# A change to a kernel

A Trainium2 kernel in raw Bass. Each change is traced through the code before it is run; then its result is given, and at the end why.

## The inputs

From the reference program:

~~~python
kernel_name = 'mk_decoder_postln_d2_seqx_r4_30f02d'
~~~

The reference program's inputs, by name, type and shape:

~~~text
x: float32 [8, 256, 512]
ctx_2048: float32 [8, 256, 512]
L0_attn_Wq: float32 [512, 512]
L0_attn_bq: float32 [512]
L0_attn_Wk: float32 [512, 512]
L0_attn_bk: float32 [512]
L0_attn_Wv: float32 [512, 512]
L0_attn_bv: float32 [512]
L0_attn_Wo: float32 [512, 512]
L0_attn_bo: float32 [512]
L0_attn_Wi: float32 [512, 1]
L0_attn_bi: float32 [1]
L0_xattn_time_decay: float32 [512]
L0_xattn_time_first: float32 [512]
L0_ffn_gate_w: float32 [16, 512]
L0_ffn_gate_up_packed: int32 [16, 64, 768]
L0_ffn_gate_up_scales: float32 [16, 4, 768]
L0_ffn_down_packed: int32 [16, 48, 512]
L0_ffn_down_scales: float32 [16, 3, 512]
L0_ffn_shared_gate_up_packed: int32 [64, 768]
L0_ffn_shared_gate_up_scales: float32 [4, 768]
L0_ffn_shared_down_packed: int32 [48, 512]
L0_ffn_shared_down_scales: float32 [3, 512]
L1_attn_Wqkv: float32 [1536, 512]
L1_attn_bqkv: float32 [1536]
L1_attn_Wout: float32 [512, 512]
L1_attn_bout: float32 [512]
L1_xattn_Wq: float32 [512, 512]
L1_xattn_Wk: float32 [512, 512]
L1_xattn_Wv: float32 [512, 512]
L1_ffn_gate_up_packed: int32 [2816, 64]
L1_ffn_gate_up_scales: float16 [4, 2816]
L1_ffn_down_packed: int32 [512, 176]
L1_ffn_down_scales: float16 [11, 512]
~~~

## The kernel

This version passes the check below. Parts that the changes do not touch are left out, as marked.

~~~python
from contextlib import ExitStack
import numpy as np
import concourse.bass as bass
from concourse import mybir
F32 = mybir.dt.float32
F32R = mybir.dt.float32r
F16 = mybir.dt.float16
BF16 = mybir.dt.bfloat16
F8 = mybir.dt.float8e4
I32 = mybir.dt.int32
ALU = mybir.AluOpType
ACT = mybir.ActivationFunctionType
AX = mybir.AxisListType
P = 128
B, S, D = 8, 256, 512
T = B * S
C = D // P
# ... lines 18 to 20 left out
H0, HD0 = 16, 32
KEEP = min(max(1, int(S * 0.2)), S - 1)
MIN_TOKENS = 32
SLOTS = 64
# ... lines 25 to 72 left out
class Chain:
    def __init__(self, eng, sem, base=0):
        self.eng, self.sem, self.base, self.n = eng, sem, base, 0
    def __call__(self, ins):
        self.n += 1
        ins.then_inc(self.sem, 1)
        self.eng.wait_ge(self.sem, self.base + self.n)
# ... lines 80 to 83 left out
def layer_norm(nc, g, src, dst, layer, out_dram=None):
    with ExitStack() as ctx:
        def sb(name, shape, dt=F32):
            return ctx.enter_context(nc.sbuf_tensor(f"{name}_n{layer}", shape, dt))
# ... lines 88 to 99 left out
        def _(pe):
            def mean(t):
                if t >= 2:
                    pe.wait_ge(centred_ready, base + t - 1)
                for c in range(C):
                    mm = pe.matmul(mean_ps[t % 2][:, :], g.const("mean"), tile(src, t)[:, c, :],
# ... lines 106 to 121 left out
        def _(dve):
            def centre(t):
# ... lines 124 to 126 left out
                dve.tensor_tensor(centred[t % 2][:, :, :], tile(src, t), bc(mean_ps[t % 2][:, :], 1, [P, C, TT]),
                                  ALU.subtract).then_inc(centred_ready, 1)
            centre(0)
            for t in range(NT):
# ... lines 131 to 133 left out
                dve.tensor_tensor(tile(dst, t), centred[t % 2][:, :, :], bc(rs[t % 2][:, :], 1, [P, C, TT]),
# ... lines 135 to 153 left out
        def _(sp):
            sp.wait_ge(normed, base + NT)
            if out_dram is not None:
                sp.dma_start(out_dram, dst[:, :, :]).then_inc(g.stored, 16)
                sp.wait_ge(g.stored, g.stored_base + 16)
def sparse_select(nc, g, a):
    with ExitStack() as ctx:
        def sb(name, shape, dt=F32):
            return ctx.enter_context(nc.sbuf_tensor("s_" + name, shape, dt))
        def sem(name):
            return ctx.enter_context(nc.semaphore("s_" + name))
# ... lines 165 to 181 left out
        row_ps = [ctx.enter_context(nc.psum_tensor(f"s_row{i}", [P, 512], F32)) for i in range(2)]
        xsel_ps = [ctx.enter_context(nc.psum_tensor(f"s_xs{i}", [P, 512], F32)) for i in range(2)]
        loaded, weights, wib_ready = sem("loaded"), sem("weights"), sem("wib_ready")
# ... lines 185 to 191 left out
        def _(sp):
# ... lines 193 to 196 left out
            for t in range(NT):
                sp.dma_start(g.xt[:, :, t * TT:(t + 1) * TT], a["xt"][:, :, t * TT:(t + 1) * TT]).then_inc(loaded, 16)
            for dst, src in ((wk[:, :, :], a["wk0"]), (wv[:, :, :], a["wv0"]), (bk[:, :], a["bk0"]), (bv[:, :], a["bv0"])):
                sp.dma_start(dst, src).then_inc(weights, 16)
            with sp.Fori(0, B // 2) as i:
                for u in range(2):
                    sp.wait_ge(gathered, 2 * i + u + 1)
                    sp.dma_start(xtok[u][:, :, :], a["xtok"][:, bass.ds(4 * i + 2 * u, 2), :]).then_inc(tok_loaded[u], 16)
# ... lines 205 to 209 left out
        def _(act):
# ... lines 211 to 214 left out
            with act.Fori(0, B // 2) as i:
                for u in range(2):
                    act.wait_ge(gathered, 2 * i + u + 3)
                    act.activation(xsel[:, :, bass.ds(2 * i + u, 1), :],
                                   xsel_ps[u][:, :].rearrange("p (c o s) -> p c o s", c=C, o=1),
                                   ACT.Copy).then_inc(xsel_copied, 1)
        @block.vector
        def _(dve):
# ... lines 223 to 228 left out
            step(dve.tensor_reduce(own[:, :], sel[:, :, :], AX.X, ALU.add))
# ... lines 230 to 236 left out
            dve.tensor_reduce(n_ge, ge[:, :, :, :].rearrange("p b q j -> p (b q) j"), AX.X, ALU.add)
            step(dve.tensor_reduce(n_gt, gt[:, :, :, :].rearrange("p b q j -> p (b q) j"), AX.X, ALU.add))
# ... lines 239 to 242 left out
            step(dve.tensor_reduce(ties, ge[:, :, :, :].rearrange("p b q j -> p (b q) j"), AX.X, ALU.add))
            step(dve.tensor_tensor(ties, ties, n_gt, ALU.add))
# ... lines 245 to 255 left out
            dve.wait_ge(weights, 64)
            dve.wait_ge(zeroed, 2)
            for m in range(C):
                dve.wait_ge(row_done, 3 + m)
                ps = row_ps[m % 2][:, :].rearrange("p (b s) -> p b s", b=B)
                for j in range(4):
                    r = slice(32 * j, 32 * j + 32)
                    last = dve.scalar_tensor_tensor(g.keys[r, m, :, j * SLOTS:(j + 1) * SLOTS], valid[r, :, 0:SLOTS],
                                                    bk[r, m:m + 1], ps[r, :, :], ALU.mult, ALU.add)
                last.then_inc(row_used, 1)
            for b in range(B):
                dve.wait_ge(row_done, 3 + C + b)
                ps = row_ps[b % 2][:, :].rearrange("p (n two d) -> p n two d", two=2, d=HD0)
                for u in range(2):
                    r = slice(64 * u, 64 * u + 64)
                    last = dve.tensor_copy(g.values[r, b, :, 32 * u:32 * u + 32], ps[r, :, u, :])
                last.then_inc(row_used, 1)
        @block.tensor
        def _(pe):
            pe.wait_ge(wib_ready, 1)
            for t in range(NT):
                for c in range(C):
                    mm = pe.matmul(imp_ps[:, t * TT:(t + 1) * TT], wib[:, c, :], g.xt[:, c, t * TT:(t + 1) * TT],
                                   start=c == 0, stop=c == C - 1)
                mm.then_inc(imp_done, 1)
            pe.wait_ge(sel_ready, 1)
            sel_v = sel[:, :, :].rearrange("p (b q) s -> p b q s", q=2)
            for n in range(2):
                for q in range(2):
                    mm = pe.matmul(row_ps[n][:, :], g.const("ones"), sel_v[:, 4 * n:4 * n + 4, q, :],
                                   start=q == 0, stop=q == 1)
                mm.then_inc(row_done, 1)
            pe.sem_inc(gathered, 2)
            pe.sem_inc(xsel_copied, 2)
            with pe.Fori(0, B // 2) as i:
                for u in range(2):
                    pe.wait_ge(tok_loaded[u], 16 * i + 16)
                    pe.wait_ge(xsel_copied, 2 * i + u + 1)
                    for c in range(C):
                        for q in range(2):
                            mm = pe.matmul(xsel_ps[u][:, c * P:(c + 1) * P], xtok[u][:, q, c * P:(c + 1) * P],
                                           sel[:, bass.ds(4 * i + 2 * u + q, 1), :], start=q == 0, stop=q == 1)
                    mm.then_inc(gathered, 1)
            pe.wait_ge(xsel_copied, B + 2)
            pe.wait_ge(weights, 64)
            for m in range(C):
                pe.wait_ge(row_used, m + 1)
                for c in range(C):
                    mm = pe.matmul(row_ps[m % 2][:, :], wk[:, c, m * P:(m + 1) * P], xsel[:, c, :, 0:SLOTS],
                                   start=c == 0, stop=c == C - 1)
                mm.then_inc(row_done, 1)
            for b in range(B):
                pe.wait_ge(row_used, C + b + 1)
                for c in range(C):
                    pe.matmul(row_ps[b % 2][:, :], xsel[:, c, b, :], wv[:, c, :], start=c == 0, stop=False)
                pe.matmul(row_ps[b % 2][:, :], valid[0:1, b, :], bv[:, :], start=False, stop=True).then_inc(row_done, 1)
def sparse_attention(nc, g, a):
    scale = HD0 ** -0.5
    with ExitStack() as ctx:
        def sb(name, shape, dt=F32):
            return ctx.enter_context(nc.sbuf_tensor("a0_" + name, shape, dt))
        def sem(name):
            return ctx.enter_context(nc.semaphore("a0_" + name))
        def ps(name, shape):
            return ctx.enter_context(nc.psum_tensor("a0_" + name, shape, F32))
        wq = sb("wq", [P, C, D])
        wo = sb("wo", [P, C, D])
        bq = sb("bq", [P, C])
        bo = sb("bo", [P, C])
        q_sb = sb("q", [P, C, S])
        v_sb = sb("v", [P, H0 // 2, 64])
        e_sb = [sb(f"e{i}", [P, H0, SLOTS]) for i in range(2)]
        mx = [sb(f"mx{i}", [P, H0]) for i in range(2)]
        e0 = [sb(f"e0{i}", [P, H0]) for i in range(2)]
        den = [sb(f"den{i}", [P, H0]) for i in range(2)]
        pt = sb("pt", [P, H0 // 2, S])
# ... lines 332 to 422 stand in the diff
                    dve.wait_ge(exped, 2 * b + q + 1)
                    step(dve.tensor_reduce(den[q][:, :], e_sb[q][:, :, :], AX.X, ALU.add))
                    step(dve.scalar_tensor_tensor(den[q][:, :], e0[q][:, :], float(S - SLOTS), den[q][:, :],
                                                  ALU.mult, ALU.add))
# ... lines 427 to 438 stand in the diff
    PIECES = C * (B // BP)
    with ExitStack() as ctx:
        def sb(name, shape, dt=F32):
            return ctx.enter_context(nc.sbuf_tensor("w_" + name, shape, dt))
        def sem(name):
            return ctx.enter_context(nc.semaphore("w_" + name))
        decay = sb("decay", [P, C])
        first = sb("first", [P, C])
        w_dec = sb("w_dec", [P, C])
        w_row = sb("w_row", [P, C, BP, S])
        names = ("pp", "prev", "eb", "kb", "kv", "aa", "bb", "e1", "e2", "num")
        buf = {n: [sb(f"{n}{i}", [P, BP, S]) for i in range(2)] for n in names}
        loaded, w_ready, row_ready = sem("loaded"), sem("w_ready"), sem("row_ready")
        den_ready, logged, inverted = sem("den_ready"), sem("logged"), sem("inverted")
        pp_done, prev_ready, diffs, exps_a, kv_ready, scanned, yexp, done, step_sem, kb_sub, e2v = (
            sem(n) for n in ("pp_done", "prev_ready", "diffs", "exps_a", "kv_ready", "scanned", "yexp", "done", "step",
                             "kb_sub", "e2v"))
        def piece(n):
            c, h = n // (B // BP), n % (B // BP)
            sl = slice(h * BP * S, (h + 1) * BP * S)
            k = g.xt[:, c, sl].rearrange("p (b s) -> p b s", b=BP)
            v = g.aux[:, c, sl].rearrange("p (b s) -> p b s", b=BP)
            return c, k, v
        def flat(x):
            return x[:, :, :].rearrange("p b s -> p (b s)")
        block = ctx.enter_context(nc.Block())
        @block.sync
        def _(sp):
            sp.dma_start(decay[:, :], a["decay"]).then_inc(loaded, 16)
            sp.dma_start(first[:, :], a["first"]).then_inc(loaded, 16)
            sp.dma_start(g.aux[:, :, :], a["ct"]).then_inc(loaded, 16)
        @block.scalar
        def _(act):
            act.wait_ge(loaded, 48)
            act.activation(w_dec[:, :], decay[:, :], ACT.Exp).then_inc(w_ready, 1)
            def early_prev(n):
                i = n % 2
                act.wait_ge(pp_done, n + 1)
                if n >= 2:
                    act.wait_ge(diffs, n - 1)
                act.activation(buf["prev"][i][:, :, 1:S], buf["pp"][i][:, :, 0:S - 1], ACT.Copy).then_inc(prev_ready, 1)
            def early(n):
                i = n % 2
                c, k, v = piece(n)
                if n == 0:
                    early_prev(n)
                act.wait_ge(diffs, n + 1)
                act.activation(buf["eb"][i][:, :, :], buf["eb"][i][:, :, :], ACT.Exp, bias=w_dec[:, c:c + 1])
                act.wait_ge(kb_sub, n + 1)
                act.activation(buf["kb"][i][:, :, :], buf["kb"][i][:, :, :], ACT.Exp).then_inc(exps_a, 1)
                act.activation(buf["e2"][i][:, :, :], buf["e2"][i][:, :, :], ACT.Exp)
                act.activation(buf["e1"][i][:, :, :], buf["e1"][i][:, :, :], ACT.Exp, scale=-1.0).then_inc(yexp, 1)
# ... lines 491 to 520 left out
        def _(dve):
# ... lines 522 to 525 left out
            for c in range(C):
                last = dve.tensor_scalar(w_row[:, c, :, :], w_row[:, c, :, :], w_dec[:, c:c + 1], None, ALU.add)
# ... lines 528 to 530 left out
            def front(n):
# ... lines 532 to 537 left out
                dve.tensor_tensor_scan(flat(buf["pp"][i]), w_row[:, c, :, :].rearrange("p b s -> p (b s)"),
                                       k.rearrange("p b s -> p (b s)"), FAR, ALU.add, ALU.max).then_inc(pp_done, 1)
            def middle(n):
# ... lines 541 to 547 left out
                step(dve.scalar_tensor_tensor(flat(buf["e1"][i]), k.rearrange("p b s -> p (b s)"), first[:, c:c + 1],
                                              flat(buf["prev"][i]), ALU.add, ALU.subtract))
# ... lines 550 to 552 left out
            def scans(n):
                i = n % 2
                dve.wait_ge(exps_a, n + 1)
                dve.tensor_tensor_scan(flat(buf["bb"][i]), flat(buf["eb"][i]), flat(buf["kb"][i]), 0.0, ALU.mult, ALU.add)
                dve.wait_ge(kv_ready, n + 1)
                step(dve.tensor_tensor_scan(flat(buf["aa"][i]), flat(buf["eb"][i]), flat(buf["kv"][i]), 0.0,
                                            ALU.mult, ALU.add))
            def back(n):
# ... lines 561 to 570 left out
                dve.tensor_tensor(t1[:, :, :], t1[:, :, :], num[:, :, :], ALU.add)
                dve.tensor_tensor(t2[:, :, :], t2[:, :, :], e2[:, :, :], ALU.add).then_inc(den_ready, 1)
            def finish(n):
# ... lines 574 to 579 left out
                dve.tensor_tensor(k, k, t1[:, :, :], ALU.add).then_inc(done, 1)
# ... lines 581 to 592 left out
def route(nc, g, a):
    NTOK = T // P
    E = E_ROUTED
    with ExitStack() as ctx:
        def sb(name, shape, dt=F32):
            return ctx.enter_context(nc.sbuf_tensor("r_" + name, shape, dt))
        def sem(name):
            return ctx.enter_context(nc.semaphore("r_" + name))
# ... lines 601 to 621 left out
        def _(pe):
            pe.wait_ge(loaded, 16)
            for t in range(NT):
                for c in range(C):
                    mm = pe.matmul(logit_ps[:, t * TT:(t + 1) * TT], wg[:, c, :], g.xt[:, c, t * TT:(t + 1) * TT],
# ... lines 627 to 638 left out
        def _(act):
            for t in range(NT):
                act.wait_ge(logits, t + 1)
                act.activation(lt[:, t * TT:(t + 1) * TT], logit_ps[:, t * TT:(t + 1) * TT], ACT.Copy).then_inc(copied, 1)
            act.wait_ge(shifted, 1)
            act.activation(p[:, :, :], p[:, :, :], ACT.Exp).then_inc(exped, 1)
            for t in range(NT):
                act.wait_ge(back, t + 1)
                act.activation(ct[:, t * TT:(t + 1) * TT], logit_ps[:, t * TT:(t + 1) * TT], ACT.Copy).then_inc(ct_ready, 1)
        @block.vector
        def _(dve):
# ... lines 650 to 655 left out
            step(dve.tensor_reduce(m[:, :], p[:, :, :], AX.X, ALU.add))
# ... lines 657 to 664 left out
            step(dve.tensor_tensor(big[0][:, :, :, :], big[0][:, :, :, :], big[1][:, :, :, :], ALU.add))
            step(dve.tensor_reduce(rank[:, :, :], big[0][:, :, :, :], AX.X, ALU.add))
            step(dve.tensor_scalar(rank[:, :, :], rank[:, :, :], TOP_K - 0.5, None, ALU.is_lt))
            step(dve.tensor_tensor(p[:, :, :], p[:, :, :], rank[:, :, :], ALU.mult))
            step(dve.tensor_reduce(m[:, :], p[:, :, :], AX.X, ALU.add))
# ... lines 670 to 676 left out
def experts(nc, g, a):
# ... lines 678 to 683 left out
    with ExitStack() as ctx:
        def sb(name, shape, dt=F32):
            return ctx.enter_context(nc.sbuf_tensor(f"x_{name}", shape, dt))
        def sem(name):
            return ctx.enter_context(nc.semaphore("x_" + name))
# ... lines 689 to 713 left out
        def each_tile(eng, output, product, down, between, late=0):
            def tile(tau, e, u, t, first=False):
                for o in range(NO):
                    output(tau, e, u, t, o)
                    if o % 2 == late:
                        if o >= 2:
                            product(tau, t, o // 2 - 1)
                        elif not first:
                            product(tau - 1, (t - 1) % NT, G_I - 1)
                    if not first:
# ... lines 724 to 727 left out
            tile(0, 0, 0, 0, first=True)
            with eng.Fori(0, E_ROUTED // 2) as i:
# ... lines 730 to 744 left out
        def _(sp):
            def raw(e):
                for half in range(2):
                    r = slice(64 * half, 64 * half + 64)
                    sp.dma_start(raw_gu[r, :, :], a["gu"][bass.ds(e, 1)].rearrange("o r g n -> (o r) g n"))\
                      .then_inc(raw_landed, 16)
                    sp.dma_start(raw_d[r, :, :], a["d"][bass.ds(e, 1)].rearrange("o r g n -> (o r) g n"))\
                      .then_inc(raw_landed, 16)
            def scales(e):
                sp.dma_start(w_d[:, :, :].rearrange("p g n -> p (g n)"),
                             a["d_s"][bass.ds(e, 1), :].to_broadcast([P, G_I * N_D])).then_inc(sc_landed, 16)
            def weights_of(tau, t):
                sp.wait_ge(weighted, G_I * tau + G_I)
                sp.dma_start(cmb[t % 2][:, :], g.combine_dram[bass.ds(tau // NT if isinstance(tau, int) else tau_e[0], 1),
# ... lines 759 to 780 left out
            with sp.Fori(0, E_ROUTED - 1) as e:
# ... lines 782 to 785 left out
        def _(pe):
            pe.sem_inc(y_done, Y_CREDIT)
            def output(tau, e, u, t, o):
                G = NO * tau + o
                if t == 0 and o == 0:
                    pe.wait_ge(gu_ready, e + 1)
                if isinstance(e, int) and e == 0 and o == 0:
                    pe.wait_ge(x_ready, t + 1)
                elif t > 0 and o == 0:
                    pe.wait_ge(x_ready, NT)
                col = (o % 2) * I_MOE + (o // 2) * P
                for q in range(G_D):
                    pe.wait_ge(*((ev_dve, 2 * G + q + 1) if q < 2 else (ev_act, 2 * G + q - 1)))
                    out = group_ps[(o * G_D + q) % G_RING]
                    for k, x in enumerate((x_hi, x_lo)):
                        mm = pe.matmul(out[:, :], w_gu[u][:, q, col:col + P], x[:, q, t * TT:(t + 1) * TT],
                                       start=k == 0, stop=k == 1)
                    mm.then_inc(group_done, 1)
# ... lines 804 to 819 left out
            def between(e, u, at):
                if at >= 1:
                    expert_now[0] = e
            each_tile(pe, output, nothing, down, between)
        @block.scalar
        def _(act):
            for t in range(NT):
                cols = slice(t * TT, (t + 1) * TT)
                act.activation(x_hi[:, :, cols], g.xt[:, :, cols], ACT.Copy).then_inc(x_high, 1)
                if t == 0:
                    convert_first = True
            act.sem_inc(ev_act, 2)
            def convert(e, u, groups):
                act.wait_ge(decoded, e + 1)
                act.activation(mark_act[:, :], raw_gu[:, 0, 0:1].bitcast(F32), ACT.Copy)
                act.activation(w_gu[u][:, groups, :], raw_gu[:, groups, :].bitcast(F8), ACT.Copy, scale=FP8_GAIN)\
                   .then_inc(gu_groups, 1)
            def output(tau, e, u, t, o):
                G = NO * tau + o
                k = part_of(t, o)
                if t == 0 and o == 0:
                    act.wait_ge(scales_ready, e + 17)
                act.wait_ge(h_done, G_I * tau + o // 2 + 1)
                for j in range(2):
                    act.wait_ge(group_done, G_D * G + j + 1)
                    act.activation(part[k][j][:, :], group_ps[(o * G_D + j) % G_RING][:, :], ACT.Copy,
                                   scale=s_gu_now[:, u, o, j:j + 1]).then_inc(ev_act, 1)
                if o % 2:
                    act.wait_ge(summed, G)
                    x = part[part_of(t, o - 1)][0]
                    act.activation(x[:, :], x[:, :], ACT.Silu).then_inc(silu_done, 1)
            def product(tau, t, n):
# ... lines 852 to 854 left out
                act.activation(h_hi[t % 2][:, n, :], h[(t * G_I + n) % 2][:, :], ACT.Copy).then_inc(h_high, 1)
            def split_down(e):
                act.wait_ge(wd_ready, e + 1)
                act.wait_ge(y_done, NT * C * e + Y_CREDIT)
                act.activation(d_hi[:, :, :], w_d[:, :, :], ACT.Copy).then_inc(d_high, 1)
            def between(e, u, at):
                if at == 1:
                    split_down(e)
                if at > 2 and more(e):
                    q = int(2 * at) - 5
                    convert(e + 1, 1 - u, slice(q, q + 1))
                if at == NT and more(e):
                    act.wait_ge(gu_groups, G_D * (e + 2))
                    act.sem_inc(gu_ready, 1)
            convert(0, 0, slice(0, G_D))
            act.wait_ge(gu_groups, 1)
            act.sem_inc(gu_ready, 1)
            act.sem_inc(gu_groups, G_D - 1)
            each_tile(act, output, product, nothing, between, late=1)
        @block.gpsimd
        def _(pool):
            pool.sem_inc(weighted, 2 * G_I)
            pool.sem_inc(h_ready, 2)
            def output(tau, e, u, t, o):
                G = NO * tau + o
                x = part[part_of(t, o)]
                pool.wait_ge(ev_dve, 2 * G + 6)
                pool.tensor_tensor(x[0][:, :], x[0][:, :], x[1][:, :], ALU.add).then_inc(summed, 1)
                if o % 2:
                    pool.wait_ge(silu_done, G_I * tau + o // 2 + 1)
                    if o == 1:
                        pool.wait_ge(cmb_landed[t % 2], landed_of(e, t))
                    x = part[part_of(t, o - 1)][0]
                    pool.tensor_tensor(x[:, :], x[:, :], cmb[t % 2][:, :], ALU.mult).then_inc(weighted, 1)
# ... lines 889 to 894 left out
            each_tile(pool, output, product, nothing, nothing)
        @block.vector
        def _(dve):
            steps = 6
            def decode(e):
# ... lines 900 to 902 left out
                dve.sem_inc(decoded, 1)
# ... lines 904 to 912 left out
            def scales_now(e, u):
                dve.tensor_copy(s_gu_now[:, u, :, :], s_gu[:, bass.ds(e, 1), :, :].rearrange("p e o g -> p (e o) g"))\
                   .then_inc(scales_ready, 1)
            def output(tau, e, u, t, o):
                G = NO * tau + o
                k = part_of(t, o)
                if t == 0 and o == 0:
                    dve.wait_ge(scales_ready, e + 17)
                for j in range(2):
                    dve.wait_ge(group_done, G_D * G + j + 3)
                    dve.wait_ge(ev_act, 2 * G + j + 3)
                    x = part[k][j][:, :]
                    dve.scalar_tensor_tensor(x, group_ps[(o * G_D + 2 + j) % G_RING][:, :],
                                             s_gu_now[:, u, o, 2 + j:3 + j], x, ALU.mult, ALU.add).then_inc(ev_dve, 1)
# ... lines 927 to 935 left out
            def down(tau, t, c):
                dve.wait_ge(y_done, C * tau + c + 1 + Y_CREDIT)
                dve.wait_ge(y_added, C * tau + c + 1)
                x = g.xt[:, c, t * TT:(t + 1) * TT]
                dve.tensor_tensor(x, x, y_ps[c % Y_RING][:, :], ALU.add).then_inc(y_added, 1)
            def between(e, u, at):
                if at == 1:
# ... lines 943 to 945 left out
                for at_which, part_of_it in ((1.5, decode), (2, decode_down), (2.5, weigh_down)):
                    if at == at_which and more(e):
                        part_of_it(e + 1)
                if at == NT and more(e):
# ... lines 950 to 954 left out
            dve.sem_inc(ev_dve, 4)
            dve.sem_inc(h_done, 2)
            dve.sem_inc(y_added, Y_RING)
# ... lines 958 to 961 left out
            for t in range(NT):
                cols = slice(t * TT, (t + 1) * TT)
                dve.wait_ge(x_high, t + 1)
                dve.tensor_tensor(x_lo[:, :, cols], g.xt[:, :, cols], x_hi[:, :, cols].bitcast(F32), ALU.subtract)\
                   .then_inc(x_ready, 1)
            dve.wait_ge(x_ready, NT)
            each_tile(dve, output, product, down, between)
LAG = 2
RING = 8
X_RING = 16
def causal_attention(nc, g, a):
    SIDE_AT = {"queries": 0, "keys": 3, "norms": 7, "values": 9, "output": 13}
    FRONT = ("queries", "keys", "norms", "values")
    def use(b, name):
        return 5 * b + (14 if name == "output" else FRONT.index(name))
    LAST_USES = 5 * B
    with ExitStack() as ctx:
        def sb(name, shape, dt=F32):
            return ctx.enter_context(nc.sbuf_tensor("c_" + name, shape, dt))
        def sem(name):
            return ctx.enter_context(nc.semaphore("c_" + name))
        def ps(name, shape):
            return ctx.enter_context(nc.psum_tensor("c_" + name, shape, F32))
        w = {n: sb(n, [P, C, D]) for n in ("wq", "wqr", "wk", "wkr", "wv", "wo")}
        bias = {n: sb(n, [P, C]) for n in ("bq", "bqr", "bk", "bkr", "bo")}
# ... lines 987 to 996 left out
        pt = [sb(f"pt{i}", [P, 3, P]) for i in range(RING)]
        at = [sb(f"at{i}", [P, C, S]) for i in range(2)]
        out_ps, den_ps, work = ps("out_ps", [P, C, S]), ps("den_ps", [P, C, S]), ps("work", [P, C, S])
        work_v = work[:, :, :].rearrange("p (k n) s -> p k (n s)", k=2)
        s_ps = [ps(f"s{i}", [P, 3, P]) for i in range(2)]
        q_loaded, k_loaded, v_loaded, o_loaded = (sem(n + "_loaded") for n in "qkvo")
        (folded, xb_ready, work_done, work_read, normed, kp_ready, s_done, exped, masked, av_done, at_ready, step_sem) = (
            sem(n) for n in ("folded", "xb_ready", "work_done", "work_read", "normed", "kp_ready", "s_done", "exped",
                             "masked", "av_done", "at_ready", "step"))
        block = ctx.enter_context(nc.Block())
        def every_batch(eng, heads):
            heads(0, 0, False, True)
            with eng.Fori(0, B // 2 - 1) as i:
                heads(2 * i + 1, 1, True, True)
                heads(2 * i + 2, 0, True, True)
            heads(B - 1, 1, True, False)
        def sides(h, b, last, following):
            for name in SIDE_AT:
                if SIDE_AT[name] == h:
                    if name == "output":
                        yield name if last else "nothing", b - 1, use(b - 1, name) if following else LAST_USES
                    elif following:
                        yield name, b + 1, use(b + 1, name)
        @block.sync
        def _(sp):
# ... lines 1022 to 1030 left out
            sp.dma_start(w["wo"][:, :, :], a["wo1"]).then_inc(o_loaded, 16)
            sp.dma_start(bias["bo"][:, :], a["bo1"]).then_inc(o_loaded, 16)
        @block.gpsimd
        def _(pool):
            def copy(b, first=False):
                if not first:
                    pool.wait_ge(work_done, use(b - 1, "values") + 1)
                pool.tensor_copy(xb[:, :, :], g.xt[:, :, bass.ts(b, S)]).then_inc(xb_ready, 1)
            def heads(b, i, last, following):
                for h in range(H1):
                    pool.wait_ge(exped, H1 * b + h + 3)
                    diagonal = pt[h % RING][:, 0:3:2, :]
                    pool.tensor_tensor(diagonal, diagonal, bc(g.const("causal"), 1, [P, 2, P]), ALU.mult)\
                        .then_inc(masked, 1)
                    if h == 0 and following:
                        copy(b + 1)
            copy(0, True)
            every_batch(pool, heads)
        @block.tensor
        def _(pe):
# ... lines 1051 to 1055 left out
            def side(name, b, i, n, first=False):
                if not first:
                    pe.wait_ge(work_read, n)
                if name == "nothing":
                    pe.sem_inc(work_done, 1)
                    return
                if name in ("queries", "keys"):
                    mm = project(w["w" + name[0]], lambda c: g.xt[:, c, bass.ts(b, S)])
# ... lines 1064 to 1073 left out
                if name == "output":
                    pe.wait_ge(at_ready, b + 1)
                    mm = project(w["wo"], lambda c: at[i][:, c, :])
                mm.then_inc(work_done, 1)
            def score(b, i, h):
# ... lines 1079 to 1082 left out
                pe.matmul(s_ps[h % 2][:, 0:2, :], kp[c % 2][:, j, 0:P], q_sb[i][:, c, :], start=True, stop=True)
                pe.matmul(s_ps[h % 2][:, 2, :], kp[c % 2][:, j, P:S], q_sb[i][:, c, P:S], start=True, stop=True)\
                  .then_inc(s_done, 1)
            def values(b, i, c, last):
# ... lines 1087 to 1089 left out
                for y in (out_ps, den_ps):
                    for k in range(2):
                        for j in range(4):
                            h = 4 * c + j
                            r = slice(32 * j, 32 * j + 32)
                            x = pt[h % RING]
# ... lines 1096 to 1101 left out
                mm.then_inc(av_done, 4)
            def heads(b, i, last, following):
                for h in range(H1 + LAG):
                    if h < H1:
                        score(b, i, h)
                    for name, of, n in sides(h, b, last, following):
# ... lines 1108 to 1111 left out
            for name in FRONT:
# ... lines 1113 to 1116 left out
                side(name, 0, 0, use(0, name), name == "queries")
            side("nothing", -1, 0, len(FRONT))
            pe.wait_ge(o_loaded, 32)
            every_batch(pe, heads)
            side("output", B - 1, 1, LAST_USES + 1)
        @block.scalar
        def _(act):
            def side(name, b, n, first=False):
                if name in ("queries", "keys"):
                    x, x2, bias_x = (q_raw, sq, bias["bq"]) if name == "queries" else (k_raw, sk, bias["bk"])
                    act.wait_ge(work_done, n + 1)
                    if not first:
# ... lines 1129 to 1136 left out
            def heads(b, i, last, following):
                for h in range(H1):
                    act.wait_ge(s_done, H1 * b + h + 1)
                    act.wait_ge(av_done, H1 * b + h + 1)
                    act.activation(pt[h % RING][:, :, :], s_ps[h % 2][:, :, :], ACT.Exp).then_inc(exped, 1)
                    for name, of, n in sides(h, b, last, following):
                        side(name, of, n)
            act.sem_inc(exped, 2)
# ... lines 1145 to 1147 left out
            every_batch(act, heads)
        @block.vector
        def _(dve):
            def side(name, b, i, n, step, first=False):
                if name == "nothing":
                    dve.wait_ge(work_done, n + 1)
                    dve.sem_inc(work_read, 1)
                if name == "output":
                    dve.wait_ge(work_done, n + 1)
                    for m in range(C):
                        x = g.xt[:, m, bass.ts(b, S)]
                        last = dve.scalar_tensor_tensor(x, work[:, m, :], bias["bo"][:, m:m + 1], x, ALU.add, ALU.add)
                    last.then_inc(work_read, 1)
                if name == "values":
                    dve.wait_ge(work_done, n + 1)
                    dve.tensor_tensor(v_sb[i][:, :, :], work_v, bc(bv[:, :], 1, [P, 2, D]), ALU.add).then_inc(work_read, 1)
                if name == "norms":
# ... lines 1165 to 1167 left out
                    if not first:
# ... lines 1169 to 1173 left out
            def spread(b, c, first=False):
                if not first:
# ... lines 1176 to 1178 left out
            def divide(b, i, c, step):
                pair = slice(c - 1, c + 1)
                dve.wait_ge(av_done, H1 * b + 4 * c + 4 + RING)
                step(dve.reciprocal(at[i][:, pair, :], den_ps[:, pair, :]))
                last = dve.tensor_tensor(at[i][:, pair, :], out_ps[:, pair, :], at[i][:, pair, :], ALU.mult)
                if c == C - 1:
                    last.then_inc(at_ready, 1)
            def heads(b, i, last, following):
                step = Chain(dve, step_sem, base + 4 * b)
                for h in range(H1 + LAG):
# ... lines 1189 to 1192 left out
                    for name, of, n in sides(h, b, last, following):
                        side(name, of, 1 - i, n, step)
                    if h == 12 and following:
                        spread(b + 1, 0)
                    if h == H1 and following:
# ... lines 1198 to 1200 left out
            dve.sem_inc(av_done, RING)
            cos, sin = (bc(rope[:, n, :], 1, [P, C, D]) for n in range(2))
            step = Chain(dve, step_sem)
            for x, landed, count in (("q", q_loaded, 80), ("k", k_loaded, 64)):
# ... lines 1205 to 1210 left out
                dve.tensor_tensor(bx, bx, br, ALU.add)
                step(dve.tensor_tensor(wx, wx, wr, ALU.add))
                dve.sem_inc(folded, 1)
# ... lines 1214 to 1221 left out
            every_batch(dve, heads)
            side("output", B - 1, 1, LAST_USES + 1, step)
def cross_attention(nc, g, a):
    SIDE_AT = {"output": 5, "queries": 8, "keys": 12, "values": 15, "query_norm": 20, "key_norm": 25}
    FRONT = ("queries", "keys", "values", "query_norm", "key_norm")
    def use(b, name):
        return 6 * b + (11 if name == "output" else FRONT.index(name))
    LAST_USE = 6 * B
    with ExitStack() as ctx:
        def sb(name, shape, dt=F32):
            return ctx.enter_context(nc.sbuf_tensor("y_" + name, shape, dt))
        def sem(name):
            return ctx.enter_context(nc.semaphore("y_" + name))
        def ps(name, shape):
            return ctx.enter_context(nc.psum_tensor("y_" + name, shape, F32))
        wq, wk, wv = (sb(n, [P, C, D]) for n in ("wq", "wk", "wv"))
# ... lines 1238 to 1244 left out
        pt = [sb(f"pt{i}", [P, 2, S]) for i in range(X_RING)]
        at = sb("at", [P, C, S])
        out_ps, den_ps = ps("out_ps", [P, C, S]), ps("den_ps", [P, C, S])
        work = ps("work", [P, C, S])
        work_v = work[:, :, :].rearrange("p (k n) s -> p k (n s)", k=2)
        s_ps = ps("s_ps", [P, 2, 2, S])
        q_loaded, k_loaded, v_loaded, ct_loaded = (sem(n + "_loaded") for n in ("q", "k", "v", "ct"))
        (zeroed, cb_ready, work_done, work_read, root_ready, normed, kp_ready, s_done, exped, av_done,
         at_ready, step_sem) = (
            sem(n) for n in ("zeroed", "cb_ready", "work_done", "work_read", "root_ready", "normed",
                             "kp_ready", "s_done", "exped", "av_done", "at_ready", "step"))
        eps = g.const("eps")[:, 1:2]
        block = ctx.enter_context(nc.Block())
        def every_batch(eng, heads):
            heads(0, 0, False, True)
            with eng.Fori(0, B // 2 - 1) as i:
                heads(2 * i + 1, 1, True, True)
                heads(2 * i + 2, 0, True, True)
            heads(B - 1, 1, True, False)
        def sides(h, b, last, following):
            for name in SIDE_AT:
                if SIDE_AT[name] == h:
                    if name == "output" and last:
                        yield name, b - 1
                    if name != "output" and following:
                        yield name, b + 1
        @block.sync
        def _(sp):
            first, rest = slice(0, 2 * S), slice(2 * S, T)
            sp.dma_start(wq[:, :, :], a["wqx"]).then_inc(q_loaded, 16)
            sp.dma_start(g.aux[:, :, first], a["ct"][:, :, first]).then_inc(ct_loaded, 16)
# ... lines 1276 to 1280 left out
        def _(pool):
# ... lines 1282 to 1287 left out
            with pool.Fori(1, B) as b:
                pool.wait_ge(work_done, use(b - 1, "values") + 1)
                pool.tensor_copy(cb[:, :, :], g.aux[:, :, bass.ts(b, S)]).then_inc(cb_ready, 1)
        @block.tensor
        def _(pe):
# ... lines 1293 to 1297 left out
            def side(name, b, n, first=False):
                if not first:
                    pe.wait_ge(work_read, n)
                if name == "queries":
                    mm = project(wq, lambda c: g.xt[:, c, bass.ts(b, S)])
# ... lines 1303 to 1314 left out
                if name == "output":
                    pe.wait_ge(at_ready, b + 1)
                    for m in range(C):
                        mm = pe.matmul(work[:, m, :], g.const("perm"), at[:, m, :], start=True, stop=True)
                mm.then_inc(work_done, 1)
            def score(b, i, h):
# ... lines 1321 to 1324 left out
                for k in range(2):
                    mm = pe.matmul(s_ps[:, h % 2, k, :], kp[c % 2][:, j, k * P:(k + 1) * P], q_sb[i][:, c, :],
                                   start=True, stop=True)
                mm.then_inc(s_done, 1)
            def values(b, i, c, last):
# ... lines 1330 to 1332 left out
                for y in (out_ps, den_ps):
                    for e in range(2):
                        for k in range(2):
                            for j in range(4):
                                pair = 4 * c + j
                                w = vp[i][e][:, k, pair, :, :] if y is out_ps else g.const("den16")[:, 32 * e:32 * e + 32]
                                mm = pe.matmul(y[32 * j:32 * j + 32, c, :], w, pt[(2 * pair + e) % X_RING][:, k, :],
                                               start=e == 0 and k == 0, stop=e == 1 and k == 1,
                                               skip_group_check=True)
                mm.then_inc(av_done, 8)
            def heads(b, i, last, following):
                for h in range(HX + LAG):
                    if h < HX:
                        score(b, i, h)
                    for name, of in sides(h, b, last, following):
                        side(name, of, use(of, name))
                        if name == "queries" and not last:
                            pe.sem_inc(work_done, 1)
# ... lines 1351 to 1353 left out
            for name in FRONT:
                if name in ("queries", "keys", "values"):
                    pe.wait_ge({"queries": q_loaded, "keys": k_loaded, "values": v_loaded}[name], 16)
                side(name, 0, use(0, name), name == "queries")
            every_batch(pe, heads)
            side("output", B - 1, LAST_USE)
        @block.scalar
        def _(act):
            def side(name, b, n, first=False):
                if name in ("queries", "keys"):
                    x, x2, k = (q_raw, sq, 1) if name == "queries" else (k_raw, sk, 2)
                    act.wait_ge(work_done, n + 1)
                    if not first:
                        act.wait_ge(normed, 2 * b - 2 + k)
                    act.activation(x2[:, :, :], work[:, :, :], ACT.Square)
                    act.activation(x[:, :, :], work[:, :, :], ACT.Copy).then_inc(work_read, 1)
# ... lines 1370 to 1375 left out
            def heads(b, i, last, following):
                for h in range(HX):
                    act.wait_ge(s_done, HX * b + h + 1)
                    act.wait_ge(av_done, HX * b + h + 1)
                    act.activation(pt[h % X_RING][:, :, :], s_ps[:, h % 2, :, :], ACT.Exp, scale=HDX ** -0.5)\
                       .then_inc(exped, 1)
                    for name, of in sides(h, b, last, following):
                        side(name, of, use(of, name))
            act.sem_inc(exped, 2)
            for name in FRONT:
                side(name, 0, use(0, name), True)
            act.sem_inc(work_read, 1)
            every_batch(act, heads)
        @block.vector
        def _(dve):
            def side(name, b, i, n, first=False):
                if name == "output":
                    x = g.xt[:, :, bass.ts(b, S)]
                    dve.wait_ge(work_done, n + 1)
                    dve.tensor_tensor(x, work[:, :, :], x, ALU.add).then_inc(work_read, 1)
# ... lines 1396 to 1404 left out
                if name == "key_norm":
                    dve.wait_ge(root_ready, 2 * b + 2)
                    if not first:
# ... lines 1408 to 1410 left out
            def spread(b, c, first=False):
                if not first:
# ... lines 1413 to 1415 left out
            def divide(b, c, step):
                pair = slice(c - 1, c + 1)
                dve.wait_ge(av_done, HX * b + 8 * c + 8 + X_RING)
                step(dve.reciprocal(at[:, pair, :], den_ps[:, pair, :]))
                last = dve.tensor_tensor(at[:, pair, :], out_ps[:, pair, :], at[:, pair, :], ALU.mult)
                if c == C - 1:
                    last.then_inc(at_ready, 1)
            def heads(b, i, last, following):
                step = Chain(dve, step_sem, C // 2 * b)
                for h in range(HX + LAG):
                    for name, of in sides(h, b, last, following):
                        side(name, of, i if name == "output" else 1 - i, use(of, name))
# ... lines 1428 to 1431 left out
                    if h == HX - 1 and following:
# ... lines 1433 to 1435 left out
            dve.sem_inc(av_done, X_RING)
# ... lines 1437 to 1443 left out
def feed_forward(nc, g, a):
    GATE, UP, DOWN, BLOCKS = 0, C, 2 * C, 3 * C
    SLICE = BLOCKS * P
    with ExitStack() as ctx:
        def sb(name, shape, dt=F32):
            return ctx.enter_context(nc.sbuf_tensor("f_" + name, shape, dt))
        def sem(name):
            return ctx.enter_context(nc.semaphore("f_" + name))
        def ps(name, shape):
            return ctx.enter_context(nc.psum_tensor("f_" + name, shape, F32))
# ... lines 1454 to 1460 left out
        at = 0
# ... lines 1462 to 1479 left out
        def wait_past(eng, sem, count):
            if not isinstance(count, int) or count > 0:
                eng.wait_ge(sem, count)
# ... lines 1483 to 1529 left out
        def _(act):
            def split_x(t):
                wait_past(act, gu_done, t * G_F)
                x = g.xt[:, :, bass.ts(t, TT)]
                act.activation(x_hi[:, :, :], x, ACT.Copy).then_inc(x_high, 1)
                act.activation(x_b[:, :, :], x, ACT.Copy).then_inc(x_high, 1)
            def split_w(n):
                act.wait_ge(w_ready, n + 1)
                act.activation(w_hi[:, n, :, :].rearrange("p b n -> p (b n)"), w32[n % 2], ACT.Copy).then_inc(w_high, 1)
            def copy_y(t):
                act.wait_ge(h_used, (t + 1) * G_F)
                act.activation(g.aux[:, :, bass.ts(t, TT)], y_ps[:, :, :], ACT.Copy).then_inc(y_copied, 1)
            def tile(t, first):
# ... lines 1543 to 1545 left out
                for n in range(G_F):
# ... lines 1547 to 1553 left out
                    act.activation(h_hi[k][:, :], h[k][:, :], ACT.Copy).then_inc(h_high, 1)
# ... lines 1555 to 1599 left out
def rms_residual(nc, g, a):
    with ExitStack() as ctx:
        def sb(name, shape, dt=F32):
            return [ctx.enter_context(nc.sbuf_tensor(f"z_{name}{i}", shape, dt)) for i in range(2)]
        def sem(name):
            return ctx.enter_context(nc.semaphore("z_" + name))
# ... lines 1606 to 1646 left out
def decoder(nc, a, out, stop=99):
    with ExitStack() as ctx:
        g = Shared()
        g.xt = ctx.enter_context(nc.sbuf_tensor("residual", [P, C, T], F32))
# ... lines 1651 to 1663 left out
        def with_aux(n, stage):
            with nc.sbuf_tensor(f"aux{n}", [P, C, T], F32) as g.aux:
# ... lines 1666 to 1679 left out
        if stop < len(plan):
            with nc.Block() as block:
                @block.sync
                def _(sp):
                    sp.dma_start(out, g.xt[:, :, :]).then_inc(g.stored, 16)
# ... lines 1685 to 1763 left out
~~~

## The check

Each version is built for the chip and then run in the instruction-level simulator with its race detector on. The run must end, and the outputs must be finite and agree with the reference within bounds. A version can fail by a data race, a semaphore race, a deadlock, NaN or inf, wrong values, a read of memory that it has not written, or a refusal by the build. The simulator fills memory that was never written with NaN and refuses most reads of bytes that still belong to an earlier tile. The race detector takes semaphore waits and drains, with what follows from them, as order. Queue order serves between TensorE's matmuls and transposes, except in the row-tile case below; on another engine it does not order a compute instruction's write after an earlier compute instruction's read, whatever the distance. It also counts as data races, when nothing orders them, two engines on one PSUM bank and 32-partition quadrant, reads included; two matmuls from different row tiles of one tiling mode into one bank and quadrant; and two Pool instructions in which different Q7 cores both read or both write the same 16 partitions, the cores being counted from each operand's start partition. A wait on an engine's compute instruction covers its earlier compute instructions. Most reads of SBUF or PSUM bytes last written under another tensor's name are refused, padding included.

## Change 1, to the kernel above

~~~diff
--- before.py
+++ after.py
@@ -332,91 +332,121 @@
         at = sb("at", [P, C, S])
         head_ps = ps("head", [P, C, S])
         s_ps = [ps(f"s{i}", [P, H0, SLOTS]) for i in range(2)]
-        pt_ps = ps("pt_ps", [P, H0 // 2, P])
-        o_ps = s_ps[0][:, :, :].rearrange("p h s -> p (h s)").rearrange("p (c q) -> p c q", c=C)
+        spare = ps("spare", [P, H0 // 2, P])
+        o_ps = spare[:, :, :].rearrange("p (c k) s -> p c (k s)", c=C)
+        t_ps = [spare[:, :, :], s_ps[0][:, :, :].rearrange("p (n two) s -> p n (two s)", two=2)]
         weights = sem("weights")
         q_done, q_copied, s_done, shifted, exped, p_ready = (sem(n) for n in ("q_done", "q_copied", "s_done", "shifted", "exped", "p_ready"))
         t_done, t_copied, v_copied, av_done, av_copied, o_done, added, step_sem = (
             sem(n) for n in ("t_done", "t_copied", "v_copied", "av_done", "av_copied", "o_done", "added", "step"))
         block = ctx.enter_context(nc.Block())
+        def every_batch(eng, batch):
+            batch(0, False, True)
+            with eng.Fori(1, B - 1) as b:
+                batch(b, True, True)
+            batch(B - 1, True, False)
         @block.sync
         def _(sp):
-            for dst, src in ((wq[:, :, :], a["wq0"]), (wo[:, :, :], a["wo0"]), (bq[:, :], a["bq0"]), (bo[:, :], a["bo0"])):
+            for dst, src in ((wq[:, :, :], a["wq0"]), (bq[:, :], a["bq0"]), (wo[:, :, :], a["wo0"]), (bo[:, :], a["bo0"])):
                 sp.dma_start(dst, src).then_inc(weights, 16)
         @block.gpsimd
         def _(pool):
-            with pool.Fori(0, B) as b:
-                pool.wait_ge(av_done, b + 1)
+            def batch(b, last, following):
+                if last:
+                    pool.wait_ge(av_done, b)
                 pool.tensor_copy(v_sb[:, :, :].rearrange("p n d -> p (n d)"),
                                  g.values[:, bass.ds(b, 1), :, :].rearrange("p b n d -> p (b n d)"))\
                     .then_inc(v_copied, 1)
+            every_batch(pool, batch)
         @block.tensor
         def _(pe):
-            pe.wait_ge(weights, 64)
-            pe.sem_inc(av_done, 1)
-            with pe.Fori(0, B) as b:
-                pe.wait_ge(av_copied, b + 1)
+            def queries(b, first=False):
+                if not first:
+                    pe.wait_ge(av_copied, b)
                 for m in range(C):
                     for c in range(C):
                         mm = pe.matmul(head_ps[:, m, :], wq[:, c, m * P:(m + 1) * P], g.xt[:, c, bass.ts(b, S)],
                                        start=c == 0, stop=c == C - 1)
                 mm.then_inc(q_done, 1)
+            def output(b):
+                pe.wait_ge(av_copied, b + 1)
+                for m in range(C):
+                    for c in range(C):
+                        mm = pe.matmul(o_ps[:, m, :], wo[:, c, m * P:(m + 1) * P], at[:, c, :],
+                                       start=c == 0, stop=c == C - 1)
+                mm.then_inc(o_done, 1)
+            def batch(b, last, following):
                 pe.wait_ge(q_copied, b + 1)
-                pe.wait_ge(added, b + 1)
                 for q in range(2):
                     for c in range(C):
                         mm = pe.matmul(s_ps[q][:, 4 * c:4 * c + 4, :], q_sb[:, c, q * P:(q + 1) * P],
                                        g.keys[:, c, bass.ds(b, 1), :], start=True, stop=True)
                     mm.then_inc(s_done, 1)
+                if last:
+                    output(b - 1)
+                if following:
+                    queries(b + 1, not last)
                 for q in range(2):
                     pe.wait_ge(p_ready, 2 * b + q + 1)
-                    pe.wait_ge(t_copied, 2 * b + q + 1)
+                    if last and q == 0:
+                        pe.wait_ge(added, b)
                     for n in range(H0 // 2):
-                        mm = pe.transpose(pt_ps[:, n, :], e_sb[q][:, 2 * n:2 * n + 2, :].rearrange("p h s -> p (h s)"),
+                        mm = pe.transpose(t_ps[q][:, n, :], e_sb[q][:, 2 * n:2 * n + 2, :].rearrange("p h s -> p (h s)"),
                                           g.const("ident"))
                     mm.then_inc(t_done, 1)
-                pe.wait_ge(t_copied, 2 * b + 3)
+                pe.wait_ge(t_copied, 2 * b + 2)
                 pe.wait_ge(v_copied, b + 1)
+                if following:
+                    pe.wait_ge(q_copied, b + 2)
                 for n in range(H0 // 2):
                     r = 64 * (n % 2)
                     mm = pe.matmul(head_ps[r:r + 64, n // 2, :], v_sb[:, n, :], pt[:, n, :], start=True, stop=True)
                 mm.then_inc(av_done, 1)
-                pe.wait_ge(av_copied, b + 2)
-                for m in range(C):
-                    for c in range(C):
-                        mm = pe.matmul(o_ps[:, m, :], wo[:, c, m * P:(m + 1) * P], at[:, c, :],
-                                       start=c == 0, stop=c == C - 1)
-                mm.then_inc(o_done, 1)
+            pe.wait_ge(weights, 64)
+            queries(0, True)
+            every_batch(pe, batch)
+            output(B - 1)
         @block.scalar
         def _(act):
-            act.wait_ge(weights, 64)
-            act.sem_inc(av_copied, 1)
-            act.sem_inc(t_copied, 1)
-            with act.Fori(0, B) as b:
+            def queries(b):
                 act.wait_ge(q_done, b + 1)
                 for m in range(C):
                     last = act.activation(q_sb[:, m, :], head_ps[:, m, :], ACT.Identity, bias=bq[:, m:m + 1])
                 last.then_inc(q_copied, 1)
+            def batch(b, last, following):
                 for q in range(2):
                     act.wait_ge(shifted, 2 * b + q + 1)
                     act.activation(e0[q][:, :], mx[q][:, :], ACT.Exp, scale=-scale)
                     act.activation(e_sb[q][:, :, :], e_sb[q][:, :, :], ACT.Exp, scale=scale).then_inc(exped, 1)
+                if following:
+                    queries(b + 1)
                 for q in range(2):
                     act.wait_ge(t_done, 2 * b + q + 1)
-                    act.activation(pt[:, :, q * P:(q + 1) * P], pt_ps[:, :, :], ACT.Copy).then_inc(t_copied, 1)
-                act.wait_ge(av_done, b + 2)
+                    act.activation(pt[:, :, q * P:(q + 1) * P], t_ps[q], ACT.Copy).then_inc(t_copied, 1)
+                act.wait_ge(av_done, b + 1)
+                if last:
+                    act.wait_ge(o_done, b)
                 act.activation(at[:, :, :], head_ps[:, :, :], ACT.Copy).then_inc(av_copied, 1)
+            act.wait_ge(weights, 64)
+            queries(0)
+            every_batch(act, batch)
         @block.vector
         def _(dve):
-            dve.wait_ge(weights, 64)
-            dve.sem_inc(added, 1)
             steps = 2 * 2 + 2 * 3
-            with dve.Fori(0, B) as b:
+            def add(b):
+                dve.wait_ge(o_done, b + 1)
+                for m in range(C):
+                    x = g.xt[:, m, bass.ts(b, S)]
+                    last = dve.scalar_tensor_tensor(x, o_ps[:, m, :], bo[:, m:m + 1], x, ALU.add, ALU.add)
+                last.then_inc(added, 1)
+            def batch(b, last, following):
                 step = Chain(dve, step_sem, b * steps)
                 for q in range(2):
                     dve.wait_ge(s_done, 2 * b + q + 1)
                     step(dve.tensor_reduce(mx[q][:, :], s_ps[q][:, :, :], AX.X, ALU.max))
                     step(dve.tensor_scalar(mx[q][:, :], mx[q][:, :], 0.0, None, ALU.max))
+                    if last:
+                        dve.wait_ge(t_done, 2 * b + q - 1)
                     dve.tensor_tensor(e_sb[q][:, :, :], s_ps[q][:, :, :], bc(mx[q][:, :], 2, [P, H0, SLOTS]),
                                       ALU.subtract).then_inc(shifted, 1)
                 for q in range(2):
@@ -427,12 +457,12 @@
                     step(dve.reciprocal(den[q][:, :], den[q][:, :]))
                     dve.tensor_tensor(e_sb[q][:, :, :], e_sb[q][:, :, :], bc(den[q][:, :], 2, [P, H0, SLOTS]),
                                       ALU.mult).then_inc(p_ready, 1)
+                    if last and q == 0:
+                        add(b - 1)
                 assert step.n == steps
-                dve.wait_ge(o_done, b + 1)
-                for m in range(C):
-                    x = g.xt[:, m, bass.ts(b, S)]
-                    last = dve.scalar_tensor_tensor(x, o_ps[:, m, :], bo[:, m:m + 1], x, ALU.add, ALU.add)
-                last.then_inc(added, 1)
+            dve.wait_ge(weights, 64)
+            every_batch(dve, batch)
+            add(B - 1)
 def wkv(nc, g, a):
     FAR = -1e38
     BP = 4
~~~

### Trace

1. The diff, hunk by hunk.
 - PSUM: `pt_ps` becomes `spare`. `o_ps` moves from `s_ps[0]` to `spare`. `t_ps` holds a view of `spare` and one of `s_ps[0]`.
 - `every_batch` runs batch 0, then `Fori(1, B - 1)`, then batch B-1.
 - Sync: the `bq` and `wo` loads swap places.
 - Pool: the `av_done` wait drops its credit and is skipped for batch 0.
 - PE: `queries` and `output` become functions. `output(b - 1)` and `queries(b + 1, not last)` now run between the scores and the transposes. The credit `pe.sem_inc(av_done, 1)` goes.
 - Act: the credits on `av_copied` and `t_copied` go. `queries(b + 1)` moves between the exponentials and the transposed copies. A wait on `o_done` guards `at`.
 - DVE: the credit on `added` goes. `add(b - 1)` follows the first `p_ready`. A wait on `t_done` comes before the `e_sb` write.

2. PSUM space and views. `head` is 4*256*4 = 4096 bytes, each `s_ps` is 16*64*4 = 4096, and `spare` is 8*128*4 = 4096. That makes four tensors of two banks, 16 KiB in all, which is the whole PSUM per partition as the Trainium skill's PSUM page gives it, and the same sum as before. `o_ps[:, m, :]` is 2*128 = 256 columns, half a bank. `t_ps[q][:, n, :]` is 128 columns and crosses no bank. The view of `s_ps[0]` is [P, 8, 128], matching the `pt` slice that receives it. Every view fits.

3. The sync hunk. Both PE and Act wait `weights, 64`, which is all four loads of 16, so the order of the loads does not matter. DVE waits 64 as well. Closed.

4. Batch 0 on PE. `queries(0, True)` writes `head_ps` without an `av_copied` wait, and q_done = 1. Act's `queries(0)` copies it, so q_copied = 1. PE passes `wait_ge(q_copied, 1)` and writes both `s_ps`, so s_done = 2. `last` is False, so there is no output. Then `queries(1, not last)` is `queries(1, True)`. Does it overwrite `head_ps` while Act still reads it? The wait q_copied >= 1 was passed before the scores, so the read of batch 0's queries has finished. q_done = 2.

5. Batch 0, transposes. Could `t_ps[1]`, which lies in `s_ps[0]`, be overwritten while DVE reads it? The transposes for q = 1 wait p_ready >= 2. Both DVE passes over `s_ps` precede that increment on the same engine, so the wait covers them. `t_ps[0]` in `spare` has had no earlier user. Act copies after t_done 1 and 2, giving t_copied = 2.

6. Batch 0, values. PE waits t_copied >= 2, v_copied >= 1 and q_copied >= 2. Act's `queries(1)` stands before its transposed copies, so q_copied reaches 2 and the queries in `head_ps` have been read before the values overwrite them. av_done = 1. Act passes `wait_ge(av_done, 1)` and writes `at`, so av_copied = 1. `queries(1)` overwrites `q_sb` only after q_done = 2, which covers the batch 0 score matmuls that read it.

7. Batch 1, beginning. DVE's wait before the first `e_sb` write is t_done >= 2*1 + 0 - 1 = 1, and for q = 1 it is 2; both are met. PE writes scores into `s_ps[0]`, which Act last read for t_copied = 2, already waited on by PE. `output(0)` waits av_copied >= 0 + 1 = 1, which is met, and `spare` has been copied by t_copied = 2. o_done = 1. No race shows up to here.

8. Batch 1, next call. `if following: queries(b + 1, not last)` with b = 1 and last = True is `queries(2, False)`. Its guard is `if not first: pe.wait_ge(av_copied, b)`, in which `b` is the function's own parameter, 2. Can av_copied be 2 here? Its only increment is Act's `act.activation(at[:, :, :], head_ps[:, :, :], ACT.Copy).then_inc(av_copied, 1)`, once per batch, and `act.sem_inc(av_copied, 1)` is deleted. After batch 0 it stands at 1. The second increment is Act's copy in batch 1.

9. What Act needs for that copy. In batch 1 Act runs the exponentials, since shifted 3 and 4 arrive. Then `queries(2)` waits `q_done, 3`. That third q_done comes from the very PE `queries(2)` that is stalled. Past it, Act would also need t_done 3 and 4 and av_done >= 2, and those PE instructions all stand after the stalled wait. So PE waits for Act's batch 1 copy, and Act waits for PE's `queries(2)`.

10. Is another source of av_copied possible? The Act, PE, Pool and DVE bodies of this function appear in full in the diff and the adjoining lines, and no other line increments it. The earlier kernel's waits of b + 1 and b + 2 with one credit agree with a start at 0. The old `queries` for batch b waited b + 1 with a credit of one, that is b real copies. The new wait for batch b also asks for b copies, but is issued one batch earlier, before copy b - 1 can exist.

11. The remaining places. Pool in batch 1 waits av_done >= 1 before overwriting `v_sb`, which is met. DVE's `add(0)` waits o_done >= 1, met, and so added = 1. DVE then finishes batch 1 and waits for s_done 5 in batch 2. Pool copies batch 1's values and waits for av_done 2. Neither releases PE or Act.

12. Forecast. Batch 0 and the start of batch 1 are ordered by the waits in steps 4 to 7, and the PSUM views are legal, so no race or refusal by the build is seen ahead of the stall. The circular wait in steps 8 and 9 depends on no timing and is met in the first trip of the loop. The run should stop with PE at av_copied >= 2 and Act at q_done >= 3.

Verdict before the run: it deadlocks (chance of passing: 3 in 100).

### Result

The version deadlocked.

~~~text
DeadlockException: Deadlock detected!
simulate(): machine quiescent with 12 timeline(s) still parked — deadlock:
  Core 0: ACT waits for PE, PE waits for ACT.
  The program has branches, so an instruction said to be still to come may never run.
  Core 0: ACT is stuck at I-758 (Activation, kernel.py:414): a0_q_done (Sem123) is 2 and must be >= 3. PE I-600 (Matmult, kernel.py:368) would add 1, but comes 19 instructions after I-13774, where PE is stuck.
  Core 0: PE is stuck at I-13774 (FusedRegOps, just before kernel.py:368): a0_av_copied (Sem133) is 1 and must be >= 2. ACT I-770 (Activation, kernel.py:429) would add 1, but comes 8 instructions after I-758, where ACT is stuck; 1 more instruction would add to it.
  Core 0: PL is stuc
~~~

## Trying a fix

Steps 8 and 9 found this fault. PE's line shows a0_av_copied at 1, needing 2: the guard inside `queries(2, False)`. ACT's line shows a0_q_done at 2, needing 3. Queries now run one batch early, so the guard must ask for b - 1 copies.

~~~diff
--- before.py
+++ after.py
@@ -363,5 +363,5 @@
             def queries(b, first=False):
                 if not first:
-                    pe.wait_ge(av_copied, b)
+                    pe.wait_ge(av_copied, b - 1)
                 for m in range(C):
                     for c in range(C):
~~~

In batch b the call for b + 1 now waits for b copies, which `output(b - 1)` has already awaited, so it cannot stall. The copy of batch b - 1 is the last read of `head_ps` before that write, and the values of batch b still wait for `q_copied` b + 2. The guards of `spare`, `at`, `pt`, `e_sb` and `v_sb` count correctly up to batch B - 1. The remaining risk is a race in the rotated loop that the stall hid. Chance of passing: 93 in 100.

The patched version passed the check.

The pass confirms that the circular wait is gone and shows no race behind it on the checked runs; the patched version was not run on a chip. The patch cures the fault. It adds no order beyond what `output(b - 1)` already awaits in that batch, and it keeps the early queries, so nothing of the change is given up. No other printed place needs mending.

## Why change 1 failed

The deciding rule comes from the code: each engine's stream reaches its waits in order, and here each engine waits for an increment that stands behind the other's wait. Before the change, queries opened their own batch, when the previous batch's copy out of `head_ps` was already due from Act, so asking for it could not close a cycle. A chip would hang too, since the debugging page of the Trainium skill names unsatisfiable semaphore waits as a cause of hangs; not run there.

The trace in hindsight. The forecast was right. Step 8 decided it by evaluating the guard with the function's own parameter, step 9 closed the cycle, and step 10 found the shift by one batch; the message confirms the two stalled waits. Step 11's Pool wait for av_done 2 is not settled by the part of the message shown. The patched version settles that the new PSUM views and the remaining waits hold under the checker.

To carry over. When a change moves a stage for batch b+1 ahead of the end of batch b, recompute each wait inside the moved function with its own argument, and check that the awaited increment does not stand behind that stage on the other engine.
